# A change to a kernel

A Trainium2 kernel in raw Bass for eight cores. Each change is traced through the code before it is run; then its result is given, and at the end why.

## The inputs

The reference program's inputs, by name, type and shape, before any split over the cores:

~~~text
L0_attn_x: float32 [8, 2048, 1024]
L0_attn_ln_g: float32 [1024]
L0_attn_ln_b: float32 [1024]
L0_attn_Wx: float32 [1024, 1024]
L0_attn_Ww: float32 [1024, 1024]
L0_attn_bw: float32 [1024]
L0_attn_Wk: float32 [1024, 1024]
L0_attn_Wv: float32 [1024, 1024]
L0_attn_Wr: float32 [1024, 1024]
L0_attn_Wo: float32 [1024, 1024]
L0_ffn_ln_gamma: float32 [1024]
L0_ffn_ln_beta: float32 [1024]
L0_ffn_fc1_q: int32 [1024, 4096]
L0_ffn_fc1_scales: float32 [8, 4096]
L0_ffn_fc1_bias: float32 [4096]
L0_ffn_fc2_q: int32 [4096, 1024]
L0_ffn_fc2_scales: float32 [32, 1024]
L0_ffn_fc2_bias: float32 [1024]
~~~

## The kernel

This version passes the check below. Parts that the changes do not touch are left out, as marked.

~~~python
import itertools
import numpy as np
import ml_dtypes
from contextlib import ExitStack
import concourse.bass as bass
import concourse.mybir as mybir
from concourse.bass_utils import run_bass_kernel_spmd
F32 = mybir.dt.float32
F16 = mybir.dt.float16
BF16 = mybir.dt.bfloat16
I32 = mybir.dt.int32
AF = mybir.ActivationFunctionType
ALU = mybir.AluOpType
D = 1024
NH = 16
L = 128
W = 32
NSUB = 4
EPS = 1e-5
KSL = 8
T = 2048
NCH = T // L
K1_C = 64
R_C = 192
DEL_C = 320
EPS_C = 321
ES_C = 322
NE = 324
EST = 324
def build_constants():
    ind = np.triu(np.ones((L, L), np.float32))
    U = np.zeros((L, NE), np.float32)
    for h in range(2):
        ref = ind[:, 64 * h + 31]
        for s in range(64 * (h + 1)):
            U[:, K1_C * h + s] = ind[:, s] - ref
        for t in range(64 * h, 64 * (h + 1)):
            U[:, R_C + t] = ref - ind[:, t]
        U[:, ES_C + h] = -ref
    U[:, DEL_C] = -ind[:, 127]
    U[:, EPS_C] = ind[:, 95] - ind[:, 127]
    msk = (np.arange(L)[:, None] <= np.arange(L)[None, :]).astype(np.float32)
    return dict(c_U=U.astype(np.float16), c_MSK=msk.astype(ml_dtypes.bfloat16))
PRE = [("K", i) for i in range(8)] + [("Z", i) for i in range(2)] + [("R", i) for i in range(2)]
def slot_fill(s):
    p = s // 2 + 1
    if s == 0:
        return [[("R", 3)], [("R", 4)], [("R", 5)], [("V", 0), ("V", 1)], [("Z", 2)], [("Z", 3)],
                [], []]
    blks = [("V", 2 * s), ("V", 2 * s + 1)]
    if 0 < s and s + 1 < NCH:
        blks += [("Z", 2 * s + 2), ("Z", 2 * s + 3)]
    if s == 1:
        blks += [("R", 6), ("R", 7)]
    if 1 < s and p < NCH // 2:
        blks += [("K" if s % 2 == 0 else "R", 4 * p + j) for j in range(4)]
    return [blks[i:i + 1] for i in range(8)]
FILL = [slot_fill(s) for s in range(NCH)]
NF = 4
for _i in range(NF):
    FILL[NCH - 1][3 + _i] = [("F", _i)]
LEAD = [[("O", 2 * s - 2), ("O", 2 * s - 1)] if s else [("R", 2)] for s in range(NCH)]
ORDER = list(PRE)
for _s in range(NCH):
    ORDER += LEAD[_s]
    ORDER += [blk for pt in FILL[_s] for blk in pt]
ORDER += [("O", 2 * NCH - 2), ("O", 2 * NCH - 1)]
BLK_N = {blk: n for n, blk in enumerate(ORDER)}
NPB = 4
NW0 = 27
DQ_T = list(range(16, 62)) + list(range(16)) + [62, 63]
NST, NDQ = 46, 64
XT = [[s + 4] if s + 4 < NCH else [] for s in range(NCH)]
DQ_N = [0, 2] + [4] * 11 + [6, 4, 6]
DQ = [list(range(sum(DQ_N[:s]), sum(DQ_N[:s + 1]))) for s in range(NCH)]
def build():
    nc = bass.Bass("TRN2", target_bir_lowering=False,
                   dynamic_dma_scratch_size=2048)
    ctx = ExitStack()
    def din(name, shape, dt=F32):
        return nc.dram_tensor(name, shape, dt, kind="ExternalInput").ap()
    x = din("x", [T, D])
    cols = din("cols", [128, 128])
    bw = din("bw", [D])
    WxT, Ww = din("WxT", [D, D]), din("Ww", [D, D])
    Wk, Wv, Wr, Wo = (din(n, [D, D]) for n in ("Wk", "Wv", "Wr", "Wo"))
    q1, s1 = din("q1", [D, 4096], I32), din("s1", [8, 4096])
    q2, s2, b2f = din("q2", [4096, D], I32), din("s2", [32, D]), din("b2f", [D])
    c_U = din("c_U", [L, NE], F16)
    c_MSK = din("c_MSK", [L, 128], BF16)
    out = nc.dram_tensor("out", [T, D], F32, kind="ExternalOutput").ap()
    def dram(name, shape, dt):
        return nc.dram_tensor(name, shape, dt, kind="Internal").ap()
    u_d = dram("u_d", [T, D], F32)
    xn2_d = dram("xn2_d", [T, D], BF16)
    w1_d = dram("w1_d", [128, 32 * D], BF16)
    w2_d = dram("w2_d", [128, 32 * D], BF16)
    s1b_d = dram("s1b_d", [8, 4096], BF16)
    s2b_d = dram("s2b_d", [32, D], BF16)
    ARENA = (nc.sbuf_bytes_remaining - 64) & ~31
    arena = nc.alloc_sbuf_tensor("arena", [128, ARENA], mybir.dt.uint8)
    abase = nc.lookup_mloc(arena).addr
    at = [abase]
    def sb(name, shape, dt):
        o = at[0]
        at[0] = (o + int(np.prod(shape[1:])) * mybir.dt.size(dt) + 31) & ~31
        assert at[0] <= abase + ARENA, (name, at[0] - abase)
        return nc.alloc_sbuf_tensor_at(name, shape, dt, offset=o)
    colt = sb("colt", [128, 128], F32)
    gcol, bcol, g2col, b2col = (colt[:, KSL * i:KSL * (i + 1)] for i in range(4))
    b1col = colt[:, 32:64]
    idn = colt[:, 64:128].bitcast(BF16)
    m3c = sb("m3c", [128, 4 * NCH], F32)
    bn1, bn2, bn3 = (sb(f"bn{i}", [128, 12], F32) for i in (1, 2, 3))
    mv1 = [sb(f"mv1{i}", [128, 4], F32) for i in range(2)]
    rs1 = [sb(f"rs1{i}", [128, 2], F32) for i in range(2)]
    mv2 = [sb(f"mv2{i}", [128, 4], F32) for i in range(2)]
    mv3 = [sb(f"mv3{i}", [128, 4], F32) for i in range(2)]
    rs2 = [sb(f"rs2{i}", [128, 1], F32) for i in range(2)]
    nm3 = [sb(f"nm3{i}", [128, 1], F32) for i in range(2)]
    bnst = sb("bnst", [128, 2 * 12], F32)
    mv = sb("mv", [128, 2 * 2], F32)
    rs = sb("rs", [128, 2 * 4], F32)
    nhalf = sb("nhalf", [128, 2], F32)
    cU = sb("cU", [128, NE], F16)
    msk = sb("msk", [128, 128], BF16)
    bwrow = sb("bwrow", [128, D + 128], BF16)
    ones = bwrow[0:1, D:D + 128]
# ... lines 129 to 133 left out
    for i in range(2):
        vtm.append(sb(f"vtm{i}", [128, D], BF16))
        Eb.append(sb(f"Eb{i}", [128, KSL, EST], BF16))
    ktil = sb("ktil", [128, KSL, 64], BF16)
    kt3 = sb("kt3", [128, KSL, 128], BF16)
# ... lines 139 to 146 left out
    xn_fm[2] = sb("xn_fm2", [128, KSL, 256], BF16)
    xn_fm[0] = sb("xn_fm0", [128, KSL, 256], BF16)
    dbase = at[0]
    xb = [sb(f"xb{i}", [128, D], F32) for i in range(2)]
    zs = [sb(f"zs{i}", [128, 512], F32) for i in range(2)]
    rz = [sb(f"rz{i}", [128, 512], F32) for i in range(1)]
    xn_tm = sb("xn_tm", [128, D], BF16)
    kfm = [sb(f"kfm{i}", [128, KSL, 256], BF16) for i in range(2)]
    rfm = [sb(f"rfm{i}", [128, KSL, 256], BF16) for i in range(2)]
    spb = [sb(f"spb{i}", [128, D], F16) for i in range(2)]
    khtm = sb("khtm", [128, D], BF16)
    S = [sb(f"S{i}", [128, 512], BF16) for i in range(2)]
    Sd = sb("Sd", [128, 512], F32)
    Sa = sb("Sa", [128, 512], F32)
    yfm = [sb(f"yfm{i}", [128, D], BF16) for i in range(2)]
    dqw = [sb(f"dqw{i}", [128, D], BF16) for i in range(2)]
    wO = sb("wO", [128, KSL * D], BF16)
    dend = at[0]
    qbase = at[0]
    dqi = [sb(f"dqi{i}", [128, D], I32) for i in range(3)]
    obase = at[0]
    sc1 = sb("sc1", [128, 4 * D], BF16)
    rbase = at[0]
    xr = [sb(f"xr{i}", [128, D], F32) for i in range(3)]
    xn2b = [sb(f"xn2b{i}", [128, D], BF16) for i in range(2)]
    NRA, NRB = 6, 6
    at[0] = ebase
    wsa = [sb(f"wsa{i}", [128, D], F32) for i in range(NRA)]
    assert at[0] <= eend
    at[0] = qbase
    wsb = [sb(f"wsb{i}", [128, D], F32) for i in range(3)]
    at[0] = rbase
    wsb += [sb(f"wsb{i + 3}", [128, D], F32) for i in range(3)]
    xq = [nc.alloc_sbuf_tensor_at(f"xq{i}", [128, D], F32, offset=nc.lookup_mloc(rfm[i]).addr)
          for i in range(2)]
    at[0] = wbase
    fw1 = sb("fw1", [128, 32 * D], BF16)
    assert at[0] == hbase
    fh = sb("fh", [128, 32 * 512], BF16)
    assert at[0] <= xbase
    at[0] = xbase
    fxn2 = [sb("fxn20", [128, KSL * 512], BF16)]
    assert at[0] == dbase
    fw2 = sb("fw2", [128, 32 * D], BF16)
    fu = [sb("fu0", [128, D], F32)]
    assert at[0] <= dend
    at[0] = qbase
    fxn2.append(sb("fxn21", [128, KSL * 512], BF16))
    b2h = sb("b2h", [128, D], F32)
    assert at[0] == obase
    fo = [sb(f"fo{i}", [128, D], F32) for i in range(2)]
    assert at[0] == rbase
    ft = [sb(f"ft{i}", [128, D], F32) for i in range(2)]
    fu += [sb(f"fu{i}", [128, D], F32) for i in range(1, 3)]
    up = nc.alloc_psum_tensor("up", [128, 1024], F32).ap()
    op = nc.alloc_psum_tensor("op", [128, 512], F32).ap()
    pb = [nc.alloc_psum_tensor(f"pb{i}", [128, 512], F32).ap() for i in range(NPB)]
    tb = nc.alloc_psum_tensor("tb", [128, 512], F32).ap()
    tbb = tb.bitcast(BF16)
    mbanks = [up[:, 0:512], up[:, 512:1024], op, tb] + pb
    f1b = [up[:, 0:512], up[:, 512:1024], op]
    def sem(name):
        return ctx.enter_context(nc.semaphore(name))
    d_c0, d_const, d_bw, d_scl = sem("d_c0"), sem("d_const"), sem("d_bw"), sem("d_scl")
    d_wa = [sem(f"d_wa{i}") for i in range(NRA)]
    d_wb = [sem(f"d_wb{i}") for i in range(NRB)]
    s_init, s_bw = sem("s_init"), sem("s_bw")
    s_ck, s_cw, s_cp = sem("s_ck"), sem("s_cw"), sem("s_cp")
    s_Mmm, s_Mev = sem("s_Mmm"), sem("s_Mev")
    d_x = [sem("d_x0"), sem("d_x1")]
    d_xq = [sem("d_xq0"), sem("d_xq1")]
    s_b1, s_v1, s_p1, s_xn, s_tx, s_xnf = (sem("s_b1"), sem("s_v1"), sem("s_p1"),
                                           sem("s_xn"), sem("s_tx"), sem("s_xnf"))
    s_mm = {kd: sem(f"s_mm{kd}") for kd in "ZKRVO"}
    s_za, s_ze, s_zl, s_sp = sem("s_za"), sem("s_ze"), sem("s_zl"), sem("s_sp")
    s_re, s_rl, s_r, s_k, s_v = sem("s_re"), sem("s_rl"), sem("s_r"), sem("s_k"), sem("s_v")
    s_Emm, s_E, s_kt, s_rt, s_r0 = (sem("s_Emm"), sem("s_E"), sem("s_kt"), sem("s_rt"),
                                    sem("s_r0"))
    s_P, s_pe, s_PV, s_y = sem("s_P"), sem("s_pe"), sem("s_PV"), sem("s_y")
    s_sa, s_Sa, s_Sd, s_S = sem("s_sa"), sem("s_Sa"), sem("s_Sd"), sem("s_S")
    d_xt, d_kh = sem("d_xt"), sem("d_kh")
    d_xr = [sem(f"d_xr{i}") for i in range(3)]
    d_u = [sem(f"d_u{i}") for i in range(3)]
    d_n = [sem("d_n0"), sem("d_n1")]
    s_b2, s_v2, s_p2, s_u, s_b3, s_v3, s_p3 = (sem("s_b2"), sem("s_v2"), sem("s_p2"), sem("s_u"),
                                               sem("s_b3"), sem("s_v3"), sem("s_p3"))
    s_x2 = sem("s_x2")
    d_dqi = [sem(f"d_dqi{i}") for i in range(3)]
    d_sc = sem("d_sc")
    d_dqw = [sem("d_dqw0"), sem("d_dqw1")]
    s_dq = sem("s_dq")
    d_w1 = [sem(f"d_w1{i}") for i in range(4)]
    d_w2 = [sem(f"d_w2{i}") for i in range(6)]
    d_b2 = sem("d_b2")
    d_fx = [sem(f"d_fx{i}") for i in range(2)]
    d_mi = [sem(f"d_mi{j}") for j in range(3)]
    d_o = [sem("d_o0"), sem("d_o1")]
    s_b2h, s_fx, s_f1, s_silu, s_f2 = (sem("s_b2h"), sem("s_fx"), sem("s_f1"),
                                       sem("s_silu"), sem("s_f2"))
    s_xp, s_t, s_bn, s_mv, s_rs = sem("s_xp"), sem("s_t"), sem("s_bn"), sem("s_mv"), sem("s_rs")
    s_id, s_out = sem("s_id"), sem("s_out")
    s_free = {"Z": s_sp, "K": s_k, "R": s_re, "V": s_v, "O": s_u, "F": s_silu}
    s_mm["F"] = s_f1
    def tx_bank(c):
        return op.bitcast(BF16) if c in (1, 3) else tbb
    def x_home(c):
        if c in (2, 3):
            return xq[c - 2], 1, d_xq[c - 2]
        return xb[c % 2], (c // 2 if c >= 4 else 1), d_x[c % 2]
    def sync_prog(e):
        def x_load(c):
            dst, _, done = x_home(c)
            if c >= 4:
                e.wait_ge(s_xn, 1 + (c - 4) if c < 6 else c - 1)
            e.dma_start(out=dst[:, :], in_=x[L * c:L * (c + 1), :]).then_inc(done, 16)
        def wk_load(n):
            if n >= NRA:
                e.wait_ge(s_ck, n - NRA + 1)
            e.dma_start(out=wsa[n % NRA][:, :],
                        in_=Wk[128 * n:128 * (n + 1), :]).then_inc(d_wa[n % NRA], 16)
        def ww_load(n):
            h, j = n // 4, n % 4
            r = 8 + n
            if r - NRA < 8:
                e.wait_ge(s_ck, r - NRA + 1)
            else:
                e.wait_ge(s_cw, r - NRA - 7)
            e.dma_start(out=wsa[r % NRA][:, :].rearrange("q (a f) -> q a f", a=2),
                        in_=Ww[256 * j:256 * (j + 1), 512 * h:512 * (h + 1)].rearrange(
                            "(a q) f -> q a f", q=128)).then_inc(d_wa[r % NRA], 16)
        def wb_load(n):
            if n >= NRB:
                e.wait_ge(s_cp, n - NRB + 1)
            src = (WxT, Wr, Wv, Wo)[n // 8]
            e.dma_start(out=wsb[n % NRB][:, :],
                        in_=src[128 * (n % 8):128 * (n % 8 + 1), :]).then_inc(d_wb[n % NRB], 16)
# ... lines 283 to 349 left out
    def xr_load(e, s):
        if s >= 3:
            e.wait_ge(d_u[s % 3], 16 * (s // 3))
        e.dma_start(out=xr[s % 3][:, :],
                    in_=x[L * s:L * (s + 1), :]).then_inc(d_xr[s % 3], 16)
    def xn_transpose(e, c):
        p, t0 = c // 2, 128 * (c % 2)
        e.wait_ge(s_xn, c + 1)
        if p >= 3:
            e.wait_ge(s_mm["V"], 4 * (p - 2))
        e.dma_start_transpose(out=xn_fm[p % 3][:, :, t0:t0 + 128],
                              in_=xn_tm[:, :]).then_inc(d_xt, 16)
    def k_transpose(e, c):
        e.wait_ge(s_kt, 4 * (c + 1))
        if c:
            e.wait_ge(s_sa, c)
        e.dma_start_transpose(out=khtm[:, :].rearrange("q (k f) -> q k f", k=KSL),
                              in_=kt3[:, :, :].rearrange("q k t -> q (k t)")).then_inc(d_kh, 16)
    def attn_stores(e, c):
        e.wait_ge(s_u, 2 * (c + 1))
        e.dma_start(out=u_d[L * c:L * (c + 1), :], in_=xr[c % 3][:, :]).then_inc(d_u[c % 3], 16)
        e.wait_ge(s_x2, c + 1)
        e.dma_start(out=xn2_d[L * c:L * (c + 1), :],
                    in_=xn2b[c % 2][:, :]).then_inc(d_n[c % 2], 16)
    def dq_load(e, n):
        t = DQ_T[n]
        if t < 32:
            blk, j = t // 8, t % 8
            src = q1[128 * j:128 * (j + 1), 1024 * blk:1024 * (blk + 1)]
        else:
            src = q2[128 * (t - 32):128 * (t - 31), :]
        e.dma_start(out=dqi[n % 3][:, :], in_=src).then_inc(d_dqi[n % 3], 16)
    def dq_store(e, n):
        t = DQ_T[n]
        e.wait_ge(s_dq, n + 1)
        if n < NST:
            dst = w1_d if t < 32 else w2_d
            e.dma_start(out=dst[:, D * (t % 32):D * (t % 32 + 1)],
                        in_=dqw[n % 2][:, :]).then_inc(d_dqw[n % 2], 16)
        if n + 3 < NDQ:
            dq_load(e, n + 3)
    def fx_load(e, g):
        e.dma_start_transpose(out=fxn2[g % 2][:, :].rearrange("q (k t) -> q k t", k=KSL),
                              in_=xn2_d[512 * g:512 * (g + 1), :]).then_inc(d_fx[g % 2], 16)
    def w1_load(e, b):
        for t in range(2):
            e.wait_ge(d_dqw[t], 16 * 4 * (b - 1))
        e.dma_start(out=fw1[:, 8192 * b:8192 * (b + 1)],
                    in_=w1_d[:, 8192 * b:8192 * (b + 1)]).then_inc(d_w1[b], 16)
    def u_load(e, c):
        e.dma_start(out=fu[c % 3][:, :],
                    in_=u_d[L * c:L * (c + 1), :]).then_inc(d_mi[c % 3], 16)
    def sync_ffn(e):
        e.wait_ge(s_mm["V"], 32)
        w1_load(e, 3)
        attn_stores(e, NCH - 2)
        e.wait_ge(s_sp, 32)
        e.wait_ge(s_r, 32)
        e.wait_ge(d_xt, 16 * (NCH - 5))
# ... lines 409 to 419 left out
        for b in range(3):
            e.wait_ge(d_u[b], 16 * (6 if b == 0 else 5))
        for b in range(2):
            e.wait_ge(d_n[b], 16 * 8)
# ... lines 424 to 446 left out
    def tensor_prog(e):
# ... lines 448 to 450 left out
        e.wait_ge(s_xnf, 2)
        for k in range(KSL):
            e.wait_ge(s_ck, k + 1)
            for m in range(4):
                for q in range(2):
                    f0 = D * k + 128 * (2 * m + q)
                    ins = e.matmul(pb[m][:, 256 * q:256 * (q + 1)], wK[:, f0:f0 + 128],
                                   xn_fm[0][:, k, :], start=(k == 0 and q == 0),
                                   stop=(k == KSL - 1), skip_group_check=True)
                if k == KSL - 1:
                    ins.then_inc(s_mm["K"], 1)
            if k == 2:
                tensor_xT(e, 2)
            if k == 5:
                tensor_xT(e, 3)
        for blk in PRE[4:8]:
            tensor_block(e, blk)
        def m_mul(h, m, k):
            if k == 0:
                if h:
                    e.wait_ge(s_Mev, m + 1)
                elif m == 2:
                    e.wait_ge(s_xnf, 4)
                elif m >= 4:
                    e.wait_ge(s_k, m + 1)
            ins = e.matmul(mbanks[m], wO[:, D * k + 128 * m:D * k + 128 * (m + 1)],
                           wV[:, D * k + 512 * h:D * k + 512 * (h + 1)], start=(k == 0),
                           stop=(k == KSL - 1), skip_group_check=True)
            if k == KSL - 1:
                ins.then_inc(s_Mmm, 1)
        for h in range(2):
            kb = (6, 4)[h]
            for k in range(KSL):
                if h == 0:
                    e.wait_ge(s_cp, k + 1)
                e.wait_ge(s_cw, 4 * h + k // 2 + 1)
                if k < kb:
                    for m in range(8):
                        m_mul(h, m, k)
            for m in range(8):
                for k in range(kb, KSL):
                    m_mul(h, m, k)
        e.wait_ge(s_Mev, 16)
        for blk in PRE[8:]:
            tensor_block(e, blk)
        for s in range(NCH):
            tensor_slot(e, s)
        tensor_ffn(e)
    def tensor_xT(e, c):
        e.wait_ge(s_xn, c + 1)
        if c == 4:
            e.wait_ge(s_Mev, 16)
        if c >= 2:
            e.wait_ge(s_xnf, c - 1)
        for k in range(KSL):
            ins = e.transpose(tx_bank(c)[:, 128 * k:128 * (k + 1)], xn_tm[:, 128 * k:128 * (k + 1)],
                              idn[:, :])
        ins.then_inc(s_tx, 1)
    def tensor_block(e, blk):
        kd, idx = blk
        n = BLK_N[blk]
        bank = pb[n % NPB]
        if n >= NPB:
            pk, pi = ORDER[n - NPB]
            e.wait_ge(s_free[pk], pi + 1)
        if kd == "F":
            tensor_f1(e, 0, idx, bank)
            return
        if kd == "O":
            c, h = idx // 2, idx % 2
            e.wait_ge(s_y, 2 * c + 2)
            if idx == 0:
                e.wait_ge(s_cp, 32)
            for k in range(KSL):
                ins = e.matmul(bank, yfm[c % 2][:, 128 * k:128 * (k + 1)],
                               wO[:, D * k + 512 * h:D * k + 512 * (h + 1)], start=(k == 0),
                               stop=(k == KSL - 1), skip_group_check=True)
        elif kd in "ZV":
            c, h = idx // 2, idx % 2
            w = wM if kd == "Z" else wV
            e.wait_ge(s_xnf, c + 1)
            if kd == "Z" and idx == 0:
                e.wait_ge(s_bw, 2)
            if kd == "V" and idx == 0:
                e.wait_ge(s_cp, 24)
            xs = xn_fm[(c // 2) % 3]
            t0 = 128 * (c % 2)
            for k in range(KSL):
                ins = e.matmul(bank, xs[:, k, t0:t0 + 128],
                               w[:, D * k + 512 * h:D * k + 512 * (h + 1)], start=(k == 0),
                               stop=(k == KSL - 1 and kd == "V"), skip_group_check=True)
            if kd == "Z":
                ins = e.matmul(bank, ones, bwrow[0:1, 512 * h:512 * (h + 1)], start=False,
                               stop=True, skip_group_check=True)
        else:
            p, m = idx // 4, idx % 4
            w = wK if kd == "K" else wR
            e.wait_ge(s_xnf, 2 * p + 2)
            if kd == "R" and idx == 0:
                e.wait_ge(s_cp, 16)
            for q in range(2):
                f0 = 128 * (2 * m + q)
                for k in range(KSL):
                    ins = e.matmul(bank[:, 256 * q:256 * (q + 1)], w[:, D * k + f0:D * k + f0 + 128],
                                   xn_fm[p % 3][:, k, :], start=(k == 0), stop=(k == KSL - 1),
                                   skip_group_check=True)
        ins.then_inc(s_mm[kd], 1)
    def tensor_E(e, c, sl):
        if c == 0 and sl == 0:
            e.wait_ge(d_const, 32)
        if sl < 2:
            if c:
                e.wait_ge(s_pe, 2 * c)
        else:
            e.wait_ge(s_E, 8 * c + sl - 1)
        e.wait_ge(s_sp, 2 * c + 1 + sl // 4)
        e.matmul(up[:, 512 * (sl % 2):512 * (sl % 2) + NE], spb[c % 2][:, 128 * sl:128 * (sl + 1)],
                 cU[:, :], start=True, stop=True, skip_group_check=True).then_inc(s_Emm, 1)
    def tensor_P(e, c, hh):
        e.wait_ge(s_kt, 4 * c + 2 * (hh + 1))
        e.wait_ge(s_rt, 2 * c + hh + 1)
        if hh:
            e.wait_ge(s_pe, 2 * c + 1)
        else:
            e.wait_ge(s_E, 8 * c + 8)
        for i in range(NSUB):
            sr = W * (i + 1)
            kh = ktil if i < 2 else kt3
            for q in range(4):
                sl = 4 * hh + q
                for u in range(2):
                    ins = e.matmul(up[0:sr, 512 * u + 128 * q + 32 * i:512 * u + 128 * q + 32 * i + 32],
                                   kh[64 * u:64 * u + 64, sl, 0:sr],
                                   rtil[64 * u:64 * u + 64, sl, 32 * i:32 * i + 32],
                                   start=True, stop=True, skip_group_check=True)
        ins.then_inc(s_P, 1)
    def tensor_PV(e, c, hh):
        e.wait_ge(s_r0, 2 * c + hh + 1)
        if c or hh:
            e.wait_ge(s_y, 2 * c + hh)
        if c:
            e.wait_ge(s_S, c)
        e.wait_ge(s_v, 2 * c + 2)
        for q in range(4):
            sl = 4 * hh + q
            for u in range(2):
                e.matmul(op[64 * u:64 * u + 64, 128 * q:128 * (q + 1)],
                         S[c % 2][64 * u:64 * u + 64, 64 * sl:64 * (sl + 1)],
                         rt0[64 * u:64 * u + 64, sl, :], start=(q == 0), stop=False,
                         skip_group_check=True)
        e.wait_ge(s_pe, 2 * c + hh + 1)
        for q in range(4):
            sl = 4 * hh + q
            for u in range(2):
                h = 2 * sl + u
                ins = e.matmul(op[64 * u:64 * u + 64, 128 * q:128 * (q + 1)],
                               vtm[c % 2][:, 64 * h:64 * (h + 1)],
                               pev[hh][:, 512 * u + 128 * q:512 * u + 128 * (q + 1)],
                               start=False, stop=(q == 3), skip_group_check=True)
        ins.then_inc(s_PV, 1)
    def tensor_sadd(e, c):
        e.wait_ge(d_kh, 16 * (c + 1))
        if c:
            e.wait_ge(s_S, c)
        else:
            e.wait_ge(s_xnf, 5)
        for h in range(NH):
            ins = e.matmul(tb[64 * (h % 2):64 * (h % 2) + 64, 64 * (h // 2):64 * (h // 2) + 64],
                           khtm[:, 64 * h:64 * (h + 1)], vtm[c % 2][:, 64 * h:64 * (h + 1)],
                           start=True, stop=True, skip_group_check=True)
        ins.then_inc(s_sa, 1)
    def tensor_slot(e, s):
        def fill(i):
            for blk in FILL[s][i]:
                tensor_block(e, blk)
        tensor_E(e, s, 0)
        tensor_E(e, s, 1)
        for blk in LEAD[s]:
            tensor_block(e, blk)
        tensor_E(e, s, 2)
        tensor_E(e, s, 3)
        fill(0)
        tensor_E(e, s, 4)
        tensor_E(e, s, 5)
        fill(1)
        tensor_E(e, s, 6)
        tensor_E(e, s, 7)
        fill(2)
        if s == 0:
            tensor_xT(e, 4)
        fill(3)
        tensor_P(e, s, 0)
        fill(4)
        tensor_PV(e, s, 0)
        tensor_P(e, s, 1)
        fill(5)
        tensor_PV(e, s, 1)
        fill(6)
        if s + 1 < NCH:
            tensor_sadd(e, s)
        fill(7)
    def tensor_f1(e, g, n, bank):
        fx = fxn2[g % 2]
        if g == 0 and n % 8 == 0:
            if n < 16:
                e.wait_ge(s_dq, NST + n + 8)
            else:
                e.wait_ge(d_w1[n // 8], 16)
        for k in range(KSL):
            if n == 0:
                e.wait_ge(s_fx, KSL * g + k + 1)
            c0 = 8192 * (n // 8) + 1024 * k + 128 * (n % 8)
            ins = e.matmul(bank, fw1[:, c0:c0 + 128],
                           fx[:, 512 * k:512 * (k + 1)], start=(k == 0),
                           stop=(k == KSL - 1), skip_group_check=True)
        ins.then_inc(s_f1, 1)
    def tensor_ffn(e):
        e.wait_ge(s_pe, 2 * NCH)
        for g in range(4):
            for n in range(NF if g == 0 else 0, 32):
                N = 32 * g + n
                if N == NF + 2:
                    tensor_block(e, ("O", 2 * NCH - 2))
                    tensor_block(e, ("O", 2 * NCH - 1))
                    e.wait_ge(s_y, 2 * NCH)
# ... lines 676 to 681 left out
            for j in range(4):
                for hf in range(2):
# ... lines 684 to 686 left out
                    for k in range(32):
# ... lines 688 to 691 left out
                        if i == 0 and k >= 30:
                            e.wait_ge(s_dq, NDQ + k - 31)
                        ins = e.matmul(pb[i % 4], fh[:, 512 * k + 128 * j:512 * k + 128 * (j + 1)],
                                       fw2[:, D * k + 512 * hf:D * k + 512 * (hf + 1)],
                                       start=(k == 0), stop=(k == 31), skip_group_check=True)
                    ins.then_inc(s_f2, 1)
    def vector_prog(e):
# ... lines 699 to 701 left out
        vector_ln1(e, 0)
        vector_ln1(e, 1)
        vector_xnf(e, 0)
        vector_xnf(e, 1)
        vector_ln1(e, 2)
        vector_ln1(e, 3)
        vector_xnf(e, 2)
        vector_xnf(e, 3)
        for n in range(8):
            h, j = n // 4, n % 4
            r = 8 + n
            e.wait_ge(d_wa[r % NRA], 16 * (r // NRA + 1))
            e.tensor_copy(out=wV[:, 2 * D * j:2 * D * (j + 1)].rearrange("q (a f) -> q a f", a=2)
                          [:, :, 512 * h:512 * (h + 1)],
                          in_=wsa[r % NRA][:, :].rearrange("q (a f) -> q a f", a=2)).then_inc(s_cw, 1)
        e.wait_ge(d_bw, 32)
        for h in range(2):
            e.tensor_copy(out=bwrow[0:1, 512 * h:512 * (h + 1)],
                          in_=zs[h][0:1, :]).then_inc(s_bw, 1)
        vector_ln1(e, 4)
        for blk in PRE:
            vector_block(e, blk)
        for s in range(NCH):
            vector_slot(e, s)
        vector_ln2(e, NCH - 1)
        vector_u(e, NCH - 1)
        for n in range(NDQ - 2, NDQ):
            vector_dequant(e, n)
        vector_ffn(e)
    def vector_ln1(e, c):
        m = mv1[c % 2]
        xt, n, landed = x_home(c)
        e.wait_ge(landed, 16 * n)
        for h in range(2):
            e.bn_stats(out=bn1[:, 6 * h:6 * h + 6],
                       in_=xt[:, 512 * h:512 * (h + 1)]).then_inc(s_b1, 1)
        e.wait_ge(s_b1, 3 * c + 2)
        if c >= 2:
            e.wait_ge(s_p1, 2 * (c - 1))
        e.bn_aggr(out=m[:, 0:2], in_=bn1[:, :]).then_inc(s_b1, 1)
        e.wait_ge(s_b1, 3 * c + 3)
        e.tensor_scalar(out=m[:, 2:3], in0=m[:, 1:2], scalar1=(1.0 + EPS), scalar2=EPS * EPS,
                        op0=ALU.mult, op1=ALU.add).then_inc(s_v1, 1)
    def vector_xnf(e, c):
        p = c // 2
        t0 = 128 * (c % 2)
        if c < 5:
            e.wait_ge(s_tx, c + 1)
        else:
            e.wait_ge(d_xt, 16 * (c - 4))
        if c == 0:
            e.wait_ge(d_c0, 16)
        for k in range(KSL):
            xf = xn_fm[p % 3][:, k, t0:t0 + 128]
            ins = e.tensor_scalar(out=xf,
                                  in0=tx_bank(c)[:, 128 * k:128 * (k + 1)] if c < 5 else xf, scalar1=gcol[:, k:k + 1],
                                  scalar2=bcol[:, k:k + 1], op0=ALU.mult, op1=ALU.add)
        ins.then_inc(s_xnf, 1)
    def vector_block(e, blk):
        kd, idx = blk
        bank = pb[BLK_N[blk] % NPB]
        c, h = idx // 2, idx % 2
        if kd == "Z":
            e.wait_ge(s_zl, idx + 1)
            if c >= 2:
                e.wait_ge(s_Emm, 8 * (c - 1))
            e.scalar_tensor_tensor(out=spb[c % 2][:, 512 * h:512 * (h + 1)], in0=bank, scalar=0.0,
                                   in1=zs[idx % 2][:, :], op0=ALU.max,
                                   op1=ALU.add).then_inc(s_sp, 1)
    def vector_kt(e, c, hh):
        p, t0 = c // 2, 128 * (c % 2)
        a, b = 4 * hh, 4 * hh + 4
        Ec = Eb[c % 2]
        e.wait_ge(s_E, 8 * c + b)
        e.wait_ge(s_k, 4 * p + 2 * (hh + 1))
        e.wait_ge(s_r, 4 * p + 2 * (hh + 1))
        if c:
            e.wait_ge(s_P, 2 * c - 1 + hh)
            if hh == 0:
                e.wait_ge(d_kh, 16 * c)
                e.wait_ge(s_r0, 2 * c)
        for h, kh in enumerate((ktil, kt3)):
            n = 64 * (h + 1)
            e.tensor_mul(out=kh[:, a:b, :], in0=kfm[p % 2][:, a:b, t0:t0 + n],
                         in1=Ec[:, a:b, K1_C * h:K1_C * h + n]).then_inc(s_kt, 1)
        e.tensor_mul(out=rtil[:, a:b, :], in0=rfm[p % 2][:, a:b, t0:t0 + 128],
                     in1=Ec[:, a:b, R_C:R_C + 128]).then_inc(s_rt, 1)
    def vector_pe(e, c, hh):
        if c == 0 and hh == 0:
            e.wait_ge(d_const, 32)
        e.wait_ge(s_P, 2 * c + hh + 1)
        if c:
            e.wait_ge(s_PV, 2 * c - 1 + hh)
        e.tensor_tensor(out=pev[hh][:, :].rearrange("q (n t) -> q n t", t=128),
                        in0=up.rearrange("q (n t) -> q n t", t=128),
                        in1=msk[:, :].unsqueeze(1).broadcast_to([128, 8, 128]),
                        op=ALU.mult).then_inc(s_pe, 1)
    def vector_state(e, c):
        e.wait_ge(s_sa, c + 1)
        e.tensor_tensor(out=Sa[:, :].rearrange("q (s n) -> q s n", n=64),
                        in0=tb.rearrange("q (s n) -> q s n", n=64),
                        in1=Eb[c % 2][:, :, EPS_C:EPS_C + 1].broadcast_to([128, KSL, 64]),
                        op=ALU.mult).then_inc(s_Sa, 1)
        e.wait_ge(s_Sa, c + 1)
        e.wait_ge(s_Sd, c + 1)
        if c:
            e.wait_ge(s_PV, 2 * c)
        e.tensor_add(out=S[(c + 1) % 2][:, :], in0=Sd[:, :], in1=Sa[:, :]).then_inc(s_S, 1)
    def vector_ln2(e, c):
        m = mv2[c % 2]
        for h in range(2):
            e.wait_ge(s_mm["O"], 2 * c + h + 1)
            e.bn_stats(out=bn2[:, 6 * h:6 * h + 6],
                       in_=pb[BLK_N[("O", 2 * c + h)] % NPB]).then_inc(s_b2, 1)
        e.wait_ge(s_b2, 3 * c + 2)
        if c >= 2:
            e.wait_ge(s_p2, 2 * (c - 1))
        e.bn_aggr(out=m[:, 0:2], in_=bn2[:, :]).then_inc(s_b2, 1)
        e.wait_ge(s_b2, 3 * c + 3)
        e.tensor_scalar_add(out=m[:, 2:3], in0=m[:, 1:2], scalar1=EPS).then_inc(s_v2, 1)
    def vector_u(e, c):
        xu = xr[c % 3]
        e.wait_ge(s_p2, 2 * c + 1)
        e.wait_ge(d_xr[c % 3], 16 * (c // 3 + 1))
        for h in range(2):
            e.scalar_tensor_tensor(out=xu[:, 512 * h:512 * (h + 1)],
                                   in0=pb[BLK_N[("O", 2 * c + h)] % NPB], scalar=rs2[c % 2][:, 0:1],
                                   in1=xu[:, 512 * h:512 * (h + 1)], op0=ALU.mult,
                                   op1=ALU.add).then_inc(s_u, 1)
            e.wait_ge(s_u, 2 * c + h + 1)
            e.bn_stats(out=bn3[:, 6 * h:6 * h + 6],
                       in_=xu[:, 512 * h:512 * (h + 1)]).then_inc(s_b3, 1)
        m = mv3[c % 2]
        e.wait_ge(s_b3, 3 * c + 2)
        if c >= 2:
            e.wait_ge(s_p3, 3 * (c - 1))
        e.bn_aggr(out=m[:, 0:2], in_=bn3[:, :]).then_inc(s_b3, 1)
        e.wait_ge(s_b3, 3 * c + 3)
        e.tensor_scalar_add(out=m[:, 2:3], in0=m[:, 1:2], scalar1=EPS).then_inc(s_v3, 1)
        e.tensor_scalar(out=m[:, 3:4], in0=m[:, 1:2], scalar1=(1.0 + EPS), scalar2=EPS * EPS,
                        op0=ALU.mult, op1=ALU.add).then_inc(s_v3, 1)
    def vector_dequant(e, n):
        b, t = n % 2, DQ_T[n]
        if n == 0:
            e.wait_ge(d_sc, 32)
        e.wait_ge(d_dqi[n % 3], 16 * (n // 3 + 1))
        if n < NST:
            if n >= 2:
                e.wait_ge(d_dqw[b], 16 * (n // 2))
            dst = dqw[b][:, :]
        elif t < 32:
            if t % 8 == 0:
                e.wait_ge(s_mm["KR"[t // 8]], 32)
            dst = fw1[:, D * t:D * (t + 1)]
        else:
            if t == 62:
                e.wait_ge(s_mm["O"], 2 * NCH)
            dst = fw2[:, D * (t - 32):D * (t - 31)]
        scl = sc1[:, D * (t // 8):D * (t // 8 + 1)] if t < 32 else sc2[:, :]
        e.scalar_tensor_tensor(out=dst, in0=dqi[n % 3][:, :], scalar=-128.0, op0=ALU.add,
                               in1=scl, op1=ALU.mult).then_inc(s_dq, 1)
    def vector_slot(e, s):
        dq = iter(DQ[s])
        def fill(i):
            for blk in FILL[s][i]:
                vector_block(e, blk)
        def dequant(n=1):
            for t in itertools.islice(dq, n):
                vector_dequant(e, t)
        if 0 < s and s + 4 < NCH:
            vector_ln1(e, s + 4)
        if s:
            vector_ln2(e, s - 1)
        vector_kt(e, s, 0)
        if s:
            vector_u(e, s - 1)
        vector_kt(e, s, 1)
        if s > 1:
            dequant()
        fill(2)
        vector_pe(e, s, 0)
        for c in XT[s]:
            vector_xnf(e, c)
        if s:
            fill(3)
        fill(4)
        vector_pe(e, s, 1)
        fill(5)
        if s == NCH - 2:
            vector_fx(e, 0)
        dequant(6)
        if s + 1 < NCH:
            vector_state(e, s)
    def vector_fx(e, g):
        e.wait_ge(d_fx[g % 2], 16 * (g // 2 + 1))
        for k in range(KSL):
            sl = fxn2[g % 2][:, 512 * k:512 * (k + 1)]
            e.tensor_scalar(out=sl, in0=sl, scalar1=g2col[:, k:k + 1], scalar2=b2col[:, k:k + 1],
                            op0=ALU.mult, op1=ALU.add).then_inc(s_fx, 1)
    def vector_ffn(e):
        e.wait_ge(d_b2, 16)
        e.tensor_scalar_mul(out=b2h[:, :], in0=b2h[:, :], scalar1=0.5).then_inc(s_b2h, 1)
        for c in range(NCH):
            b, q = c % 2, c % 3
            e.wait_ge(s_xp, 2 * (c + 1))
            for hf in range(2):
                i = 2 * c + hf
                tl = ft[b][:, 512 * hf:512 * (hf + 1)]
                e.wait_ge(s_f2, i + 1)
                e.scalar_tensor_tensor(out=tl, in0=pb[i % 4], scalar=0.5, op0=ALU.mult,
                                       in1=tl, op1=ALU.add).then_inc(s_t, 1)
                e.wait_ge(s_t, i + 1)
                if c >= 2 and hf == 0:
                    e.wait_ge(s_mv, c - 1)
                e.bn_stats(out=bnst[:, 12 * b + 6 * hf:12 * b + 6 * hf + 6],
                           in_=tl).then_inc(s_bn, 1)
            e.wait_ge(s_bn, 2 * (c + 1))
            if c >= 2:
                e.wait_ge(s_rs, 4 * (c - 1))
            e.bn_aggr(out=mv[:, 2 * b:2 * b + 2],
                      in_=bnst[:, 12 * b:12 * (b + 1)]).then_inc(s_mv, 1)
            if c % 4 == 0 and c // 4 + 1 < 4:
                vector_fx(e, c // 4 + 1)
            e.wait_ge(d_mi[q], 16 * (c // 3 + 1))
            for h in range(1 if c < NCH - 1 else 2):
                fs = slice(0, D) if c < NCH - 1 else slice(512 * h, 512 * (h + 1))
                e.wait_ge(s_id, c + 1 + h)
                e.tensor_add(out=fo[b][:, fs], in0=fo[b][:, fs], in1=fu[q][:, fs]).then_inc(s_out, 1)
    def scalar_prog(e):
        e.wait_ge(s_init, 2)
        e.activation(out=nm3[0][:, :], in_=nhalf[:, 0:1], func=AF.Identity)
        for n in range(8):
            e.wait_ge(d_wa[n % NRA], 16 * (n // NRA + 1))
            e.activation(out=wK[:, D * n:D * (n + 1)], in_=wsa[n % NRA][:, :],
                         func=AF.Identity).then_inc(s_ck, 1)
        for blk in PRE[:8]:
            scalar_block(e, blk)
        for m in range(16):
            i, h = m % 8, m // 8
            e.wait_ge(s_Mmm, m + 1)
            e.activation(out=wM[:, D * i + 512 * h:D * i + 512 * (h + 1)], in_=mbanks[m % 8],
                         func=AF.Identity).then_inc(s_Mev, 1)
        for blk in PRE[8:]:
            scalar_block(e, blk)
        for s in range(NCH):
            scalar_slot(e, s)
        scalar_ffn(e)
    def scalar_block(e, blk):
        kd, idx = blk
        bank = pb[BLK_N[blk] % NPB]
        if kd == "F":
            if idx == 0:
                e.wait_ge(d_c0, 16)
                e.wait_ge(s_S, NCH - 1)
                e.wait_ge(s_PV, 2 * NCH - 2)
            e.wait_ge(s_f1, idx + 1)
            e.activation(out=fh[:, 512 * idx:512 * (idx + 1)], in_=bank, func=AF.Silu,
                         bias=b1col[:, idx:idx + 1]).then_inc(s_silu, 1)
        if kd == "Z":
            z = zs[idx % 2]
            e.wait_ge(s_mm["Z"], idx + 1)
            if idx >= 2:
                e.wait_ge(s_sp, idx - 1)
            e.activation(out=z[:, :], in_=bank, func=AF.Abs).then_inc(s_za, 1)
            e.wait_ge(s_za, idx + 1)
            e.activation(out=z[:, :], in_=z[:, :], func=AF.Exp, scale=-1.0).then_inc(s_ze, 1)
            e.wait_ge(s_ze, idx + 1)
            e.activation(out=z[:, :], in_=z[:, :], func=AF.Ln, bias=1.0).then_inc(s_zl, 1)
        elif kd == "K":
            p, m = idx // 4, idx % 4
            e.wait_ge(s_mm["K"], idx + 1)
            if p >= 2:
                e.wait_ge(s_kt, 4 * 2 * (p - 1))
            e.activation(out=kfm[p % 2][:, 2 * m:2 * m + 2, :].rearrange("q s t -> q (s t)"),
                         in_=bank, func=AF.Identity).then_inc(s_k, 1)
        elif kd == "V":
            c, h = idx // 2, idx % 2
            e.wait_ge(s_mm["V"], idx + 1)
            if c >= 2:
                e.wait_ge(s_sa, c - 1)
            e.activation(out=vtm[c % 2][:, 512 * h:512 * (h + 1)], in_=bank,
                         func=AF.Identity).then_inc(s_v, 1)
        elif kd == "R":
            p, m = idx // 4, idx % 4
            e.wait_ge(s_mm["R"], idx + 1)
            if idx:
                e.wait_ge(s_r, idx)
            e.activation(out=rz[0][:, :], in_=bank, func=AF.Exp, scale=-1.0).then_inc(s_re, 1)
            e.wait_ge(s_re, idx + 1)
            e.activation(out=rz[0][:, :], in_=rz[0][:, :], func=AF.Ln, bias=1.0).then_inc(s_rl, 1)
            e.wait_ge(s_rl, idx + 1)
            if p >= 2:
                e.wait_ge(s_rt, 2 * 2 * (p - 1))
            e.activation(out=rfm[p % 2][:, 2 * m:2 * m + 2, :].rearrange("q s t -> q (s t)"),
                         in_=rz[0][:, :], func=AF.Exp, scale=-1.0).then_inc(s_r, 1)
    def scalar_E(e, c, sl):
        e.wait_ge(s_Emm, 8 * c + sl + 1)
        if c >= 2 and sl == 0:
            e.wait_ge(s_S, c - 1)
            e.wait_ge(s_kt, 4 * (c - 1))
            e.wait_ge(s_rt, 2 * (c - 1))
            e.wait_ge(s_r0, 2 * (c - 1))
        e.activation(out=Eb[c % 2][:, sl, 0:NE],
                     in_=up[:, 512 * (sl % 2):512 * (sl % 2) + NE], func=AF.Exp).then_inc(s_E, 1)
    def scalar_y(e, c, hh):
        e.wait_ge(s_PV, 2 * c + hh + 1)
        if c >= 2:
            e.wait_ge(s_mm["O"], 2 * (c - 1))
        e.activation(out=yfm[c % 2][:, 512 * hh:512 * (hh + 1)], in_=op,
                     func=AF.Identity).then_inc(s_y, 1)
    def scalar_x2(e, c):
        e.wait_ge(s_p3, 3 * (c + 1))
        e.wait_ge(s_u, 2 * (c + 1))
        if c >= 2:
            e.wait_ge(d_n[c % 2], 16 * (c // 2))
        e.activation(out=xn2b[c % 2][:, :].rearrange("q (j k r) -> q k j r", j=8, k=8),
                     in_=xr[c % 3][:, :].rearrange("q (k j r) -> q k j r", j=8, k=8),
                     func=AF.Identity, scale=m3c[:, 4 * c + 1:4 * c + 2], bias=nm3[c % 2][:, 0:1]).then_inc(s_x2, 1)
    def scalar_slot(e, s):
        def fill(i):
            for blk in FILL[s][i]:
                scalar_block(e, blk)
        for sl in range(2):
            scalar_E(e, s, sl)
        for blk in LEAD[s]:
            scalar_block(e, blk)
        for sl in range(2, 4):
# ... lines 1029 to 1048 left out
    def scalar_ffn(e):
        for g in range(4):
            for n in range(NF if g == 0 else 0, 32):
                e.wait_ge(s_f1, 32 * g + n + 1)
                if n == 0 and g:
                    e.wait_ge(s_f2, 8 * g)
                if n == NF and g == 0:
                    e.wait_ge(s_PV, 2 * NCH)
                    e.wait_ge(s_r0, 2 * NCH)
                if n == NF + 7 and g == 0:
                    scalar_x2(e, NCH - 1)
                e.activation(out=fh[:, 512 * n:512 * (n + 1)],
                             in_=f1b[(32 * g + n - NF) % 3], func=AF.Silu,
                             bias=b1col[:, n:n + 1]).then_inc(s_silu, 1)
                if n == 4 and g:
                    scalar_out(e, 4 * g - 1)
            for j in range(3):
                scalar_out(e, 4 * g + j)
        scalar_out(e, NCH - 1)
    def scalar_out(e, c):
        b = c % 2
        e.wait_ge(s_rs, 4 * (c + 1))
        if c >= 2:
            e.wait_ge(d_o[b], 16 * (c // 2))
        for h in range(1 if c < NCH - 1 else 2):
            fs = slice(0, D) if c < NCH - 1 else slice(512 * h, 512 * (h + 1))
            e.activation(out=fo[b][:, fs], in_=ft[b][:, fs], func=AF.Identity,
                         scale=rs[:, 4 * b + 1:4 * b + 2],
                         bias=rs[:, 4 * b + 3:4 * b + 4]).then_inc(s_id, 1)
# ... lines 1078 to 1131 left out
    def gpsimd_r0(e, c, hh):
        a, b = 4 * hh, 4 * hh + 4
        e.wait_ge(s_rt, 2 * c + hh + 1)
        if c:
            e.wait_ge(s_PV, 2 * c - 1 + hh)
        e.tensor_tensor(out=rt0[:, a:b, :].rearrange("q s (i t) -> q s i t", t=64),
                        in0=rtil[:, a:b, :].rearrange("q s (i t) -> q s i t", t=64),
                        in1=Eb[c % 2][:, a:b, ES_C:ES_C + 2].unsqueeze(3).broadcast_to(
                            [128, 4, 2, 64]), op=ALU.mult).then_inc(s_r0, 1)
    def gpsimd_ln2(e, c):
        m = mv2[c % 2]
        e.wait_ge(s_v2, c + 1)
        if c >= 2:
            e.wait_ge(s_u, 2 * (c - 1))
        e.tensor_tensor(out=rs2[c % 2][:, :], in0=m[:, 2:3], in1=nhalf[:, 0:1],
                        op=ALU.pow).then_inc(s_p2, 1)
        e.wait_ge(s_p2, 2 * c + 1)
        e.tensor_scalar(out=m3c[:, 4 * c + 3:4 * c + 4], in0=m[:, 0:1], scalar1=rs2[c % 2][:, 0:1],
                        scalar2=-1.0, op0=ALU.mult, op1=ALU.mult).then_inc(s_p2, 1)
    def gpsimd_ln3(e, c):
# ... lines 1152 to 1186 left out
    def gpsimd_pre(e, c):
        b, q = c % 2, c % 3
        e.wait_ge(d_mi[q], 16 * (c // 3 + 1))
        if c >= 2:
            e.wait_ge(s_id, c - 1)
        e.tensor_scalar(out=ft[b][:, :], in0=fu[q][:, :],
                        scalar1=m3c[:, 4 * c:4 * c + 1], scalar2=m3c[:, 4 * c + 2:4 * c + 3],
                        op0=ALU.mult, op1=ALU.add).then_inc(s_xp, 1)
        e.wait_ge(s_xp, 2 * c + 1)
        e.tensor_add(out=ft[b][:, :], in0=ft[b][:, :], in1=b2h[:, :]).then_inc(s_xp, 1)
# ... lines 1197 to 1203 left out
def by_group(v):
    v = np.reshape(v, (8, 8, 16)).transpose(1, 0, 2)
    return np.ascontiguousarray(np.reshape(v, (KSL, 128)).T)
def hidden(a):
    lead = np.shape(a)[:-1]
    a = np.reshape(a, lead + (32, 32, 4))
    return np.ascontiguousarray(np.swapaxes(a, -3, -2)).reshape(lead + (4096,))
# ... lines 1211 to 1239 left out
~~~

## The check

Each version is built for the chip and then run in the instruction-level simulator with its race detector on. The run must end, and the outputs must be finite and agree with the reference within bounds. A version can fail by a data race, a semaphore race, a deadlock, NaN or inf, wrong values, a read of memory that it has not written, or a refusal by the build. The simulator fills memory that was never written with NaN and refuses most reads of bytes that still belong to an earlier tile.

## Change 1, to the kernel above

~~~diff
--- before.py
+++ after.py
@@ -65,7 +65,17 @@
     ORDER += LEAD[_s]
     ORDER += [blk for pt in FILL[_s] for blk in pt]
 ORDER += [("O", 2 * NCH - 2), ("O", 2 * NCH - 1)]
-BLK_N = {blk: n for n, blk in enumerate(ORDER)}
+BANK = {blk: n % 4 for n, blk in enumerate(PRE + LEAD[0] + [b for pt in FILL[0] for b in pt])}
+for _s in range(1, NCH):
+    BANK.update(zip(LEAD[_s], (0, 1)))
+    BANK.update(zip([b for pt in FILL[_s] for b in pt],
+                    (2, 3, 4, 2, 3, 0, 1, 2) if _s < NCH - 1 else (2, 3, 2, 3, 0, 1)))
+BANK.update({("O", 2 * NCH - 2): 2, ("O", 2 * NCH - 1): 3})
+PREV, _last = {}, {}
+for _b in ORDER:
+    if BANK[_b] < 4:
+        PREV[_b] = _last.get(BANK[_b])
+    _last[BANK[_b]] = _b
 NPB = 4
 NW0 = 27
 DQ_T = list(range(16, 62)) + list(range(16)) + [62, 63]
@@ -204,6 +214,7 @@
     tb = nc.alloc_psum_tensor("tb", [128, 512], F32).ap()
     tbb = tb.bitcast(BF16)
     mbanks = [up[:, 0:512], up[:, 512:1024], op, tb] + pb
+    pb.append(tb)
     f1b = [up[:, 0:512], up[:, 512:1024], op]
     def sem(name):
         return ctx.enter_context(nc.semaphore(name))
@@ -508,10 +519,11 @@
         ins.then_inc(s_tx, 1)
     def tensor_block(e, blk):
         kd, idx = blk
-        n = BLK_N[blk]
-        bank = pb[n % NPB]
-        if n >= NPB:
-            pk, pi = ORDER[n - NPB]
+        bank = pb[BANK[blk]]
+        if blk not in PREV:
+            e.wait_ge(s_Sa, idx // 2 - 1)
+        elif PREV[blk]:
+            pk, pi = PREV[blk]
             e.wait_ge(s_free[pk], pi + 1)
         if kd == "F":
             tensor_f1(e, 0, idx, bank)
@@ -612,6 +624,7 @@
         e.wait_ge(d_kh, 16 * (c + 1))
         if c:
             e.wait_ge(s_S, c)
+            e.wait_ge(s_sp, 2 * c + 3)
         else:
             e.wait_ge(s_xnf, 5)
         for h in range(NH):
@@ -759,7 +772,7 @@
         ins.then_inc(s_xnf, 1)
     def vector_block(e, blk):
         kd, idx = blk
-        bank = pb[BLK_N[blk] % NPB]
+        bank = pb[BANK[blk]]
         c, h = idx // 2, idx % 2
         if kd == "Z":
             e.wait_ge(s_zl, idx + 1)
@@ -812,7 +825,7 @@
         for h in range(2):
             e.wait_ge(s_mm["O"], 2 * c + h + 1)
             e.bn_stats(out=bn2[:, 6 * h:6 * h + 6],
-                       in_=pb[BLK_N[("O", 2 * c + h)] % NPB]).then_inc(s_b2, 1)
+                       in_=pb[BANK[("O", 2 * c + h)]]).then_inc(s_b2, 1)
         e.wait_ge(s_b2, 3 * c + 2)
         if c >= 2:
             e.wait_ge(s_p2, 2 * (c - 1))
@@ -825,7 +838,7 @@
         e.wait_ge(d_xr[c % 3], 16 * (c // 3 + 1))
         for h in range(2):
             e.scalar_tensor_tensor(out=xu[:, 512 * h:512 * (h + 1)],
-                                   in0=pb[BLK_N[("O", 2 * c + h)] % NPB], scalar=rs2[c % 2][:, 0:1],
+                                   in0=pb[BANK[("O", 2 * c + h)]], scalar=rs2[c % 2][:, 0:1],
                                    in1=xu[:, 512 * h:512 * (h + 1)], op0=ALU.mult,
                                    op1=ALU.add).then_inc(s_u, 1)
             e.wait_ge(s_u, 2 * c + h + 1)
@@ -948,7 +961,7 @@
         scalar_ffn(e)
     def scalar_block(e, blk):
         kd, idx = blk
-        bank = pb[BLK_N[blk] % NPB]
+        bank = pb[BANK[blk]]
         if kd == "F":
             if idx == 0:
                 e.wait_ge(d_c0, 16)
~~~

### Trace

1. The diff, hunk by hunk.
   - The module-level `BLK_N` goes. `BANK` (block to bank 0..4) and `PREV` (previous block of the same bank, for banks below 4) replace it.
   - `pb.append(tb)` comes after `mbanks` is formed, so pb[4] is the PSUM bank `tb`.
   - `tensor_block` takes its bank from `BANK`. It waits on `s_Sa` if the block is absent from `PREV`, else on `s_free` of the previous block.
   - `tensor_sadd` gains `e.wait_ge(s_sp, 2 * c + 3)` for c >= 1.
   - `vector_block`, `vector_ln2`, `vector_u` and `scalar_block` read pb[BANK[...]].

2. The table, by hand.
   - PRE, LEAD[0] and FILL[0] hold 12 + 1 + 7 = 20 blocks, with n % 4 as before: R2→0, R3→1, R4→2, R5→3, V0→0, V1→1, Z2→2, Z3→3.
   - Slot 1: O0→0, O1→1, V2→2, V3→3, Z4→4, Z5→2, R6→3, R7→0.
   - Slots 2 to 13 (example 2): O2→0, O3→1, V4→2, V5→3, Z6→4, Z7→2, K8→3, K9→0, K10→1, K11→2.
   - Slot 14: O26→0, O27→1, V28→2, V29→3, Z30→4, Z31→2.
   - Slot 15: O28→0, O29→1, V30→2, V31→3, F0→2, F1→3, F2→0, F3→1. Then O30→2, O31→3.
   - Every block has an entry. The only blocks with bank 4 are Z4, Z6, ..., Z30.

3. Does `if blk not in PREV` catch a first user of a bank by mistake? K0..K3 get `PREV[_b] = None`, so the key exists and `elif PREV[blk]` is false. They are also issued inline into pb[m], m = 0..3, which matches BANK. Only bank 4 blocks take the `s_Sa` branch.

4. `tb` as a Z bank. Its other writers are `tensor_xT` for c = 0, 2, 4, the products in `mbanks`, and `tensor_sadd`. Its other readers are `vector_xnf` and `vector_state`.
   - Z4 in slot 1 waits `s_Sa >= 4 // 2 - 1 = 1`. `s_Sa` reaches 1 when vector_state(0) has read `tb`.
   - That read follows sadd(0), which waited `s_xnf` 5, so transpose 4 has also been consumed.
   - Slot 7: Z16 waits 7, the read of sadd(6). Slot 14: Z30 waits 14, the read of sadd(13).
   The value is exact each time.

5. Next writer after Z: can sadd(s) overwrite the bank while ScalarE or VectorE still reads Z 2s+2? The readers are the `AF.Abs` activation (counted by `s_za`) and the `scalar_tensor_tensor` with `in0=bank` (counted by `s_sp`).
   - `s_sp` rises once per Z in index order, so Z of index 2s+2 brings it to 2s+3. For c = 1 that is 5 (Z4); for c = 14 it is 31 (Z30). Both equal `2 * c + 3`.
   - The Abs read is covered through the waits on `s_za`, `s_ze` and `s_zl` that lie before the vector instruction.
   - In c = 0 no Z lies in `tb`, and sadd(15) is not issued.
   The collision rule on the Trainium skill's PSUM page, two engines on one bank and quadrant at once, is met here by completion semaphores.

6. Accumulation bits in `tb`. A Z group starts with `start=(k == 0)` over 128 partitions and ends with the ones/bwrow product. By the skill's PSUM page the starting matmul clears the whole bank's bits on its quadrants. No other group is open in the bank, because sadd(s-1) was complete and read, and sadd(s) follows the Z group on the PE queue. Sadd uses `start=True` per 64×64 piece, and those pieces never accumulate. No sum is disturbed.

7. Banks 0..3, wait by wait.
   - Slot 1: O0 waits `s_v` 1 (V0), O1 waits `s_v` 2, V2 waits `s_sp` 3 (Z2), V3 waits `s_sp` 4, Z5 waits `s_v` 3, R6 waits `s_v` 4, R7 waits `s_u` 1 (O0).
   - Slot 2: O2 waits `s_re` 8 (R7), O3 waits `s_u` 2 (O1), V4 waits `s_sp` 6, V5 waits `s_re` 7, Z7 waits `s_v` 5, K8 waits `s_v` 6, K9 waits `s_u` 3 (O2), K10 waits `s_u` 4, K11 waits `s_sp` 8.
   - Slot 15: O28 waits `s_u` 27, O29 `s_u` 28, V30 `s_sp` 32, V31 `s_v` 30, F0 `s_v` 31, F1 `s_v` 32, F2 `s_u` 29, F3 `s_u` 30, O30 `s_silu` 1, O31 `s_silu` 2.
   Each semaphore is raised by the last PSUM reader of its kind: for O that is the read in `vector_u`, which comes after `bn_stats` in `vector_ln2`. For R it is `s_re`, since the later passes use rz.

8. Could the new waits close a cycle?
   - Z at fill(2) of slot s needs `s_Sa` s, from vector slot s-1. That instruction needs only `s_sa`, raised at the end of tensor slot s-1, plus earlier vector work. `s_Sd` is waited for after `s_Sa` is raised.
   - The earlier vector work in slot s-1 includes dequants. n = 46 (slot 13) waits `s_mm["K"]` 32, given by slot 12. n = 54 (t = 8, slot 14) waits `s_mm["R"]` 32, given by slot 13. None needs a later tensor block.
   - Sadd(s) needs Z 2s+2 on VectorE, at vector fill(2), before vector_pe(s, 0). The tensor queue already needed that `s_pe` for PV.
   - K9 at fill(5) needs vector_u(s-1), also before vector_pe(s, 0). K11 at fill(7) needs vector fill(3), between the two pe steps, already required by PV(s, 1).
   No back edge shows in the printed lines. The middle of `scalar_slot` is left out, so its exact placement of fills is unseen.

9. Which orders did the old bank waits carry as a side effect? F0 and F1 used to wait on `s_u` 29 and 30; now they wait on `s_v`. F writes `fh`, which overlays attention buffers. `scalar_block` still waits `s_S` 15 and `s_PV` 30 for F0, which covers chunk 14's S, Eb and vtm use. The F matmul inputs still wait `s_dq` 54 and `s_fx`. vector_u(14) touches xr, bn3, rs2 and its PSUM banks, and xr lies at `rbase`, well past `fh`. Part of the layout is left out (lines 129 to 133 and 139 to 146), so the exact overlay cannot be listed.

10. Hand-over to the FFN. Previously F0 had n = 20 + 8 + 120 + 6 + 4 = 158, so F0..F3 were in 2, 3, 0, 1, and O30 (n = 162) and O31 in 2 and 3. Those are the same now. `pb[i % 4]` still names banks 0..3 despite the appended element, and `f1b` does not contain `tb`. The waits in the omitted lines of `tensor_ffn` therefore meet unchanged final owners.

11. `mbanks` is a new list from `+ pb`, so the append does not lengthen it and `mbanks[m % 8]` is unaffected. `BLK_N` has no use left in the printed lines after the diff. Shapes agree: `tb` is [128, 512] F32 like the others, and no GpSimd instruction is given the bank.

12. Weighing. No fault was found, so there is none to rank. The riskiest new access is the Z group written into `tb` between two state products. `e.wait_ge(s_Sa, idx // 2 - 1)` closes its front and `e.wait_ge(s_sp, 2 * c + 3)` its back, each with the exact count at slots 1, 7 and 14 or c = 1 and 14. What remains is an unseen ordering in `scalar_slot` or an overlay in the omitted layout. The forecast is that the version passes.

Verdict before the run: it passes the check (chance of passing: 90 in 100).

### Result

The version passed the check.

## Why change 1 passed

A near version deadlocked:

~~~text
DeadlockException: Deadlock detected!
simulate(): machine quiescent with 5 timeline(s) still parked — deadlock:
  Core 0: PE waits for DVE, DVE waits for ACT, ACT waits for PE.
  Core 0: PE is stuck at I-1454 (EventSemaphore, just before kernel.py:551): s_Sa (Sem157) is 1 and must be >= 2. DVE I-8111 (TensorTensor, kernel.py:814) would add 1, but comes 27 instructions after I-8084, where DVE is stuck; 13 more instructions would add to it.
[cut]
~~~

From that version to this one:

~~~diff
--- before.py
+++ after.py
@@ -522,5 +522,5 @@
         bank = pb[BANK[blk]]
         if blk not in PREV:
-            e.wait_ge(s_Sa, idx // 2)
+            e.wait_ge(s_Sa, idx // 2 - 1)
         elif PREV[blk]:
             pk, pi = PREV[blk]
~~~

The place most easily broken is the front wait on `tb`, now also pb[4]. Z4, Z6, ..., Z30 are the only blocks absent from `PREV`, so `e.wait_ge(s_Sa, idx // 2 - 1)` guards them. In slot s the block is Z with index 2s+2, so the value is s: 1 for Z4, 7 for Z16, 14 for Z30. That is the count after `vector_state` of slot s-1 has read `tb`, the last product written there.

The near version's `idx // 2` asks for s+1, so 2 at Z4. The message shows exactly this: "s_Sa (Sem157) is 1 and must be >= 2". The second count comes from `vector_state(e, 1)`, which waits on `tensor_sadd(e, 1)`, later on the same PE queue than Z4. VectorE is parked 27 instructions earlier: with each wait counted as one instruction, counting back through the printed slot 1 code lands on Z4's `s_zl` wait. ScalarE is likely at `s_mm["Z"]`; the printed part of the message says only that ACT waits for PE.

The other side is kept by `e.wait_ge(s_sp, 2 * c + 3)`: 5 for c = 1, 31 for c = 14, after both engines have read the Z. The deciding rule, that a wait may need only increments not queued behind it, comes from the code and the message. The PSUM page's collision rule is why `tb` needs both orders. The front one has no other cover in the printed lines; the back one also follows from the `s_pe` wait ahead of sadd(s) on the PE queue, as step 8 notes, so the run does not show that the `s_sp` wait is needed. A chip run: not run.

The trace in hindsight. The forecast was right. Steps 4, 5 and 8 decided it: exact `s_Sa` and `s_sp` counts with no back edge.

Step 4 is false where it says "Its other readers are `vector_xnf` and `vector_state`": `mbanks[3]` is `tb`, so the ScalarE copy `in_=mbanks[m % 8]` reads it as well. `e.wait_ge(s_Mev, 16)` puts that read before transpose 4 and every Z there, so the conclusion stands. Step 9's list of what vector_u(14) touches leaves out mv3, which is allocated among the small tiles with bn3; its conclusion is not changed.

The bank table, the `PREV` waits and the dequant counts recount correctly. Steps 8, 9, 10 and 12 rested partly on left-out lines of `scalar_slot`, the layout and `tensor_ffn`; the pass settles those doubts for the simulator only.

To carry over. When a PSUM bank that one recurring product uses is lent to another block in between, compute both hand-over counts from the block index, and check that the increment waited for is not produced by work queued behind the wait.
